# A change to a kernel

A Trainium2 kernel in raw Bass. Each change is traced through the code before it is run; then its result is given, and at the end why.

## The inputs

From the reference program:

~~~python
kernel_name = 'mk_adj_preln_d1_adj_r2_cc79fe'
_drawn_inputs = setup_inputs
def setup_inputs(seed: int=0):
    np.random.seed(seed)
    _w = jnp.asarray
    def _rec_inputs():
        import jax
        import jax.numpy as jnp
        _gk = jax.random.key(seed)
        x = -0.0002928 + 1 * jax.random.normal(jax.random.fold_in(_gk, 1), (64, 128, 128), jnp.float32)
        _a = jax.random.bernoulli(jax.random.fold_in(_gk, 2), 0.0625, (64, 128, 128))
        adj = _a.astype(jnp.int32)
        return (x, adj)
    x, adj = _rec_inputs()
    def _L0_gnn_setup():
        import jax, jax.numpy as jnp
        import numpy as np
        OUT = 128
        NUM_LAYERS = 3
        def _gru_cell(inp, h, w_ih, w_hh, b_ih, b_hh):
            gi = inp @ w_ih.T + b_ih
            gh = h @ w_hh.T + b_hh
            i_r, i_z, i_n = jnp.split(gi, 3, axis=-1)
            h_r, h_z, h_n = jnp.split(gh, 3, axis=-1)
            r = jax.nn.sigmoid(i_r + h_r)
            z = jax.nn.sigmoid(i_z + h_z)
            n = jnp.tanh(i_n + r * h_n)
            return (1.0 - z) * n + z * h
        key = jax.random.key(seed)
        ks = jax.random.split(key, 8)
        B, N, D = (32, 256, 128)
        x = jax.random.normal(ks[0], (B, N, D), dtype=jnp.float32)
        adj = jax.random.randint(ks[1], (B, N, N), 0, 2, dtype=jnp.int32)
        s = 1.0 / np.sqrt(OUT)
        weight = jax.random.uniform(ks[2], (NUM_LAYERS, OUT, OUT), jnp.float32, -s, s)
        w_ih = jax.random.uniform(ks[3], (3 * OUT, OUT), jnp.float32, -s, s)
        w_hh = jax.random.uniform(ks[4], (3 * OUT, OUT), jnp.float32, -s, s)
        b_ih = jax.random.uniform(ks[5], (3 * OUT,), jnp.float32, -s, s)
        b_hh = jax.random.uniform(ks[6], (3 * OUT,), jnp.float32, -s, s)
        return {'x': x, 'adj': adj, 'weight': weight, 'w_ih': w_ih, 'w_hh': w_hh, 'b_ih': b_ih, 'b_hh': b_hh}
    _L0_gnn_all = _L0_gnn_setup()
    _L0_gnn_in = {k: v for k, v in _L0_gnn_all.items() if k in ('weight', 'w_ih', 'w_hh', 'b_ih', 'b_hh')}
    del _L0_gnn_all
    return {'x': x, 'adj': adj, 'L0_gnn_weight': _L0_gnn_in['weight'], 'L0_gnn_w_ih': _L0_gnn_in['w_ih'], 'L0_gnn_w_hh': _L0_gnn_in['w_hh'], 'L0_gnn_b_ih': _L0_gnn_in['b_ih'], 'L0_gnn_b_hh': _L0_gnn_in['b_hh']}
def setup_inputs(seed=0):
    import zlib
    import numpy as np
    out = dict(_drawn_inputs(seed))
    spreads = {}
    factors = {}
    for name, (base, spread) in spreads.items():
        noise = np.random.default_rng([zlib.crc32(name.encode()), seed]).standard_normal(out[name].shape)
        drawn = base * np.exp(spread * noise) if base else spread * noise
        out[name] = jnp.asarray(drawn.astype(out[name].dtype))
    for name, factor in factors.items():
        out[name] = (out[name] * factor).astype(out[name].dtype)
    return out
~~~

## The kernel

This version passes the check below.

~~~python
from contextlib import ExitStack
import concourse.bass as bass
from concourse import mybir
def gnn_residual_kernel(nc, x, adj, weight, w_ih, w_hh, b_ih, b_hh, out):
    f32, f32r, bf16, i32 = mybir.dt.float32, mybir.dt.float32r, mybir.dt.bfloat16, mybir.dt.int32
    ALU = mybir.AluOpType
    ACT = mybir.ActivationFunctionType
    B, N, D = x.shape
    L = weight.shape[0]
    P = 128
    assert N == P and D == P and L == 3
    PER = 4
    COLS = PER * N
    GROUPS = B // PER
    EPS = 1e-5
    order = [(0, 0), (0, 1), (0, 2), (1, 0), (1, 1), (0, 3), (2, 0), (1, 2), (2, 1)]
    for i in range(4, GROUPS - 2):
        order += [(l, i - l) for l in range(L)]
    F = GROUPS - 1
    order += [(0, F - 1), (1, F - 2), (0, F), (2, F - 3), (1, F - 1), (1, F), (2, F - 2), (2, F - 1), (2, F)]
    STEPS = len(order)
    at = {s: n for n, s in enumerate(order)}
    assert STEPS == L * GROUPS
    def transpose_slot(n):
        l, g = order[n]
        made = at[(l - 1, g)] if l else max(g - 3, -2)
        return max(n - 2, made + 2)
    def aggregate_slot(n):
        return max(transpose_slot(n) if order[n][0] else 0, n - 1)
    FIRST = 3 * L + 2
    RING = 3
    PERIOD = 2 * L
    ROUNDS = (STEPS - 10 - FIRST) // PERIOD
    AFTER = FIRST + ROUNDS * PERIOD
    LAST = STEPS + 2
    x_v = x.rearrange("b n d -> n b d")
    adj_v = adj.rearrange("b s t -> s b t")
    out_v = out.rearrange("b n d -> n b d")
    ctx = ExitStack()
    with ctx:
        def sb(name, shape, dt=f32):
            return ctx.enter_context(nc.sbuf_tensor(name, shape, dt))
        def sem(name):
            return ctx.enter_context(nc.semaphore(name))
        def layer_sems(name):
            return [sem(f"{name}_{l}") for l in range(L)]
        x_all = sb("x_all", [P, B * D])
        mask_all = sb("mask_all", [P, B * N])
        adj_raw = [sb(f"adj_raw{p}", [P, PER, N], i32) for p in range(2)]
        out_rows = [sb(f"out_rows{p}", [P, PER, D]) for p in range(2)]
        ident = sb("ident", [P, P])
        w_nat = sb("w_nat", [P, L, P])
        wih_nat = sb("wih_nat", [P, 3, P])
        whh_nat = sb("whh_nat", [P, 3, P])
        wT = sb("wT", [P, L, P])
        wihT = sb("wihT", [P, 3 * P])
        v_hi = [sb(f"v_hi{l}", [P, 3 * P], f32r) for l in range(L)]
        v_lo = [sb(f"v_lo{l}", [P, 3 * P], f32r) for l in range(L)]
        whh_hi = sb("whh_hi", [P, 3 * P], f32r)
        whh_lo = sb("whh_lo", [P, 3 * P], f32r)
        bi = sb("bi", [P, 3])
        bh = sb("bh", [P, 3])
        b_rz = sb("b_rz", [P, 2])
        half_power = sb("half_power", [P, PER])
        minus_mean = [sb(f"minus_mean{p}", [P, PER]) for p in range(2)]
        warm = sb("warm", [P, PER])
        stats = [sb(f"stats{p}", [P, PER, 6]) for p in range(2)]
        mean_var = [sb(f"mean_var{p}", [P, PER, 2]) for p in range(2)]
        var_eps = [sb(f"var_eps{p}", [P, PER]) for p in range(2)]
        rstd = [sb(f"rstd{p}", [P, PER]) for p in range(2)]
        relu_nat = [sb(f"relu_nat{p}", [P, COLS]) for p in range(2)]
        nat = [sb(f"nat{k}", [P, COLS]) for k in range(RING)]
        nat_rest = [sb(f"nat_rest{k}", [P, COLS]) for k in range(RING)]
        nat_last = [sb(f"nat_last{k}", [P, COLS], bf16) for k in range(RING)]
        g_hi = [sb(f"g_hi{k}", [P, COLS], f32r) for k in range(RING)]
        g_lo = [sb(f"g_lo{k}", [P, COLS], f32r) for k in range(RING)]
        r_sb = [sb(f"r{k}", [P, COLS]) for k in range(RING)]
        z_sb = [sb(f"z{k}", [P, COLS]) for k in range(RING)]
        rh = [sb(f"rh{k}", [P, COLS]) for k in range(RING)]
        n_sb = [sb(f"n{k}", [P, COLS]) for k in range(RING)]
        zd = [sb(f"zd{k}", [P, COLS]) for k in range(RING)]
        h = [[sb(f"h{l}_{p}", [P, COLS]) for p in range(2)] for l in range(L + 1)]
        h_hi = [[sb(f"h_hi{l}_{p}", [P, COLS], f32r) for p in range(2)] for l in range(L)]
        h_lo = [[sb(f"h_lo{l}_{p}", [P, COLS], f32r) for p in range(2)] for l in range(L)]
        h_spare = sb("h_spare", [P, COLS])
        def bank(name):
            return ctx.enter_context(nc.psum_tensor(name, [P, COLS], f32))
        ps_t = [bank("ps_t0"), bank("ps_t1")]
        ps_out, ps_g, ps_hn, ps_r, ps_in, ps_z = (bank(f"ps_{b}") for b in ("out", "g", "hn", "r", "in", "z"))
        ps_whhT, ps_wihT, ps_wT, ps_v = ps_hn, ps_r, ps_in, [ps_z, ps_out, ps_out]
        x_loaded = [sem(f"x_loaded{p}") for p in range(2)]
        adj_loaded = [sem(f"adj_loaded{p}") for p in range(2)]
        stored = [sem(f"stored{p}") for p in range(2)]
        final_stored = sem("final_stored")
        w_loaded, wih_loaded, whh_loaded, b_loaded = sem("w_loaded"), sem("wih_loaded"), sem("whh_loaded"), sem("b_loaded")
        ident_zero, ident_ready, power_ready = sem("ident_zero"), sem("ident_ready"), sem("power_ready")
        wT_made, wihT_made, whhT_made, v_made = sem("wT_made"), sem("wihT_made"), sem("whhT_made"), sem("v_made")
        wT_ready, wihT_ready, bias_ready = sem("wT_ready"), sem("wihT_ready"), sem("bias_ready")
        weights_hi, weights_lo = sem("weights_hi"), sem("weights_lo")
        bn_done, stats_done, var_done, rstd_done = sem("bn_done"), sem("stats_done"), sem("var_done"), sem("rstd_done")
        mean_negated, centred, relu_done, h0_done = sem("mean_negated"), sem("centred"), sem("relu_done"), sem("h0_done")
        mask_done, early_mask_done = sem("mask_done"), sem("early_mask_done")
        transposed = layer_sems("transposed")
        nat_done = layer_sems("nat_done")
        rest_done, last_done = layer_sems("rest_done"), layer_sems("last_done")
        h_hi_done, h_lo_done = layer_sems("h_hi_done"), layer_sems("h_lo_done")
        aggregated = layer_sems("aggregated")
        g_hi_done, g_lo_done = layer_sems("g_hi_done"), layer_sems("g_lo_done")
        hn_made, r_made, in_made, z_made = (layer_sems(s) for s in ("hn_made", "r_made", "in_made", "z_made"))
        r_done, z_done, rh_done, pre_done = (layer_sems(s) for s in ("r_done", "z_done", "rh_done", "pre_done"))
        n_done, diff_done, zd_done, h_done = (layer_sems(s) for s in ("n_done", "diff_done", "zd_done", "h_done"))
        out_transposed, out_ready = sem("out_transposed"), sem("out_ready")
        rows_copied, late_out_ready = sem("rows_copied"), sem("late_out_ready")
        class Step:
            def __init__(self, n, it):
                self.n, self.l, self.g0 = n, *order[n]
                self.it = it
                self.g = self.g0 + 2 * it
                self.parity = self.g0 % 2
                self.pair = self.g0 // 2 + it
                self.in_loop = not isinstance(it, int)
                self.ring = n % RING
            def user(self):
                return [Step(self.n - RING, self.it)] if self.n >= RING else []
            def before(self):
                return Step(self.n - 1, self.it) if self.n else None
        def prepared(s, it, stage, when):
            def time(n):
                if n == s:
                    return "own"
                return "early" if stage == "transpose" and aggregate_slot(n) == s else "late"
            slot_of = transpose_slot if stage == "transpose" else aggregate_slot
            return [Step(n, it) for n in range(max(s - 3, 0), min(s + 6, STEPS)) if slot_of(n) == s and time(n) == when]
        def transposed_before(st):
            return Step(st.n - 2, st.it) if st.n >= 2 else None
        def upper(a):
            return a.bitcast(bf16).rearrange("p (c half) -> p c half", half=2)[:, :, 1]
        def in_parts(st):
            return st.l > 0 and aggregate_slot(st.n) > transpose_slot(st.n)
        def parts_before(st):
            return st.g - len([g for g in range(st.g0) if not in_parts(Step(at[(st.l, g)], 0))])
        def first_steps(s, it, lead, done):
            n = s + lead
            return [Step(n, it)] if n < STEPS and order[n][0] == 0 and order[n][1] >= done else []
        def run_slots(eng, slot):
            for s in range(FIRST):
                slot(s, 0)
            with eng.Fori(0, ROUNDS) as it:
                for s in range(FIRST, FIRST + PERIOD):
                    slot(s, it)
            for s in range(AFTER, LAST):
                slot(s, 0)
        SPARE = [(1, 2), (2, F)]
        def state(l, st):
            return h_spare if (l, st.g0) in SPARE and not st.in_loop else h[l][st.parity]
        def gates(s, it):
            return [Step(s, it)] if 0 <= s < STEPS else []
        def soon(st):
            return not st.in_loop and any(user.l == st.l + 1 and user.g0 == st.g0
                                          for user in prepared(st.n + 2, 0, "transpose", "early"))
        FINAL = Step(STEPS - 1, 0)
        HALVES = [slice(k * COLS // 2, (k + 1) * COLS // 2) for k in range(2)]
        Z_BANKS, OUT_BANKS = [ps_z, ps_g], [ps_hn, ps_in]
        final_rows = relu_nat[0]
        EARLY = [Step(at[(0, g)], 0) for g in range(3)]
        V_MADE = {0: 1, 3: 2}
        V_TAKEN = {2: 1, 4: 2}
        def wait_for_mask(eng, g):
            if isinstance(g, int) and g in (1, 2):
                eng.wait_ge(early_mask_done, g)
            else:
                eng.wait_ge(mask_done, g + 1)
        block = ctx.enter_context(nc.Block())
        @block.sync
        def _(sp):
            def load_x(g, p):
                sp.dma_start(x_all[:, bass.ts(g, COLS)].rearrange("n (b d) -> n b d", d=D),
                             x_v[:, bass.ts(g, PER), :]).then_inc(x_loaded[p], 16)
            def load_adj(g, p):
                sp.dma_start(adj_raw[p][:, :, :], adj_v[:, bass.ts(g, PER), :]).then_inc(adj_loaded[p], 16)
            def load_after(g, p):
                sp.wait_ge(stats_done, g + 1)
                wait_for_mask(sp, g)
                load_x(g + 2, p)
                load_adj(g + 2, p)
            def store(g, p):
                sp.wait_ge(out_ready, g + 1)
                store_rows(g, p)
            def store_rows(g, p):
                sp.dma_start(out_v[:, bass.ts(g, PER), :], out_rows[p][:, :, :]).then_inc(stored[p], 16)
            STORES_BEHIND = 4
            load_x(0, 0)
            sp.dma_start(w_nat[:, :, :], weight.rearrange("l d e -> d l e")).then_inc(w_loaded, 16)
            load_adj(0, 0)
            load_x(1, 1)
            load_adj(1, 1)
            with nc.allow_non_contiguous_dma(reason="columns of biases"):
                sp.dma_start(bi[:, :], b_ih.rearrange("(c p) -> p c", p=P)).then_inc(b_loaded, 16)
                sp.dma_start(bh[:, :], b_hh.rearrange("(c p) -> p c", p=P)).then_inc(b_loaded, 16)
            for g in range(STORES_BEHIND):
                load_after(g, g % 2)
            with sp.Fori(0, (GROUPS - 2 - STORES_BEHIND) // 2) as it:
                for p in range(2):
                    load_after(2 * it + (STORES_BEHIND + p), p)
                    store(2 * it + p, p)
            for g in range(GROUPS - 2 - STORES_BEHIND, F - 2):
                store(g, g % 2)
            for k, g in enumerate((F - 2, F - 1)):
                sp.wait_ge(late_out_ready, k + 1)
                store_rows(g, g % 2)
            sp.wait_ge(out_ready, F)
            sp.dma_start(out_v[:, F * PER:, :],
                         final_rows[:, :].rearrange("n (b d) -> n b d", d=D)).then_inc(final_stored, 16)
            sp.wait_ge(stored[0], 16 * (GROUPS // 2))
            sp.wait_ge(stored[1], 16 * (GROUPS // 2 - 1))
            sp.wait_ge(final_stored, 16)
        @block.gpsimd
        def _(pool):
            pool.memset(ident[:, :], 0.0).then_inc(ident_zero, 1)
            pool.memset(half_power[:, :], -0.5).then_inc(power_ready, 1)
            pool.wait_ge(ident_zero, 1)
            pool.affine_select(out=ident[:, :], in_=ident[:, :], compare_op=ALU.not_equal, fill=1.0, base=0,
                               pattern=[[-1, P]], channel_multiplier=1).then_inc(ident_ready, 1)
            pool.wait_ge(power_ready, 1)
            def inverse_deviation(st):
                pool.wait_ge(var_done, st.g + 1)
                pool.tensor_tensor(rstd[st.parity][:, :], var_eps[st.parity][:, :], half_power[:, :], ALU.pow) \
                    .then_inc(rstd_done, 1)
            def first_state(st):
                pool.wait_ge(h_lo_done[0], st.g + 1)
                if st.g0 >= 2 or st.in_loop:
                    pool.wait_ge(diff_done[0], st.g - 1)
                pool.tensor_tensor(h[0][st.parity][:, :], h_hi[0][st.parity][:, :].bitcast(f32),
                                   h_lo[0][st.parity][:, :].bitcast(f32), ALU.add).then_inc(h0_done, 1)
            def difference(st):
                pool.wait_ge(n_done[st.l], st.g + 1)
                if st.l == 0:
                    pool.wait_ge(h0_done, st.g + 1)
                for last in st.user():
                    pool.wait_ge(h_done[last.l], last.g + 1)
                pool.tensor_tensor(zd[st.ring][:, :], state(st.l, st)[:, :], n_sb[st.ring][:, :], ALU.subtract) \
                    .then_inc(diff_done[st.l], 1)
            def update(st):
                pool.wait_ge(z_done[st.l], st.g + 1)
                pool.wait_ge(diff_done[st.l], st.g + 1)
                pool.tensor_tensor(zd[st.ring][:, :], z_sb[st.ring][:, :], zd[st.ring][:, :], ALU.mult) \
                    .then_inc(zd_done[st.l], 1)
            def state_lo(st):
                pool.wait_ge(h_hi_done[st.l + 1], st.g + 1)
                pool.tensor_tensor(h_lo[st.l + 1][st.parity][:, :], state(st.l + 1, st)[:, :],
                                   h_hi[st.l + 1][st.parity][:, :].bitcast(f32), ALU.subtract) \
                    .then_inc(h_lo_done[st.l + 1], 1)
            def mask(st):
                pool.wait_ge(adj_loaded[st.parity], 16 * (st.pair + 1))
                pool.tensor_scalar(mask_all[:, bass.ts(st.g, COLS)],
                                   adj_raw[st.parity][:, :, :].rearrange("s b t -> s (b t)"),
                                   0, 0, ALU.is_equal, ALU.is_equal).then_inc(early_mask_done, 1)
            def state_last(st):
                pool.wait_ge(rest_done[st.l], parts_before(st) + 1)
                pool.tensor_tensor(nat_last[st.ring][:, :], nat_rest[st.ring][:, :], upper(nat_rest[st.ring][:, :]),
                                  ALU.subtract).then_inc(last_done[st.l], 1)
            def late_residual(st):
                pool.wait_ge(rows_copied, st.g - (F - 3))
                rows = out_rows[st.parity][:, :, :].rearrange("n b d -> n (b d)")
                pool.tensor_tensor(rows, rows, x_all[:, bass.ts(st.g, COLS)], ALU.add).then_inc(late_out_ready, 1)
            def slot(s, it):
                if s == 0:
                    inverse_deviation(EARLY[0])
                    inverse_deviation(EARLY[1])
                    mask(EARLY[1])
                    mask(EARLY[2])
                    inverse_deviation(EARLY[2])
                for st in prepared(s - 1, it, "transpose", "late") if s else []:
                    if in_parts(st):
                        state_last(st)
                made = [st for st in gates(s - 2, it) if st.l < L - 1]
                for st in gates(s - 1, it):
                    if st.n != FINAL.n:
                        difference(st)
                        for new in made:
                            if soon(new):
                                state_lo(new)
                        update(st)
                for new in made:
                    if not soon(new):
                        state_lo(new)
                if s in (FINAL.n, FINAL.n + 1):
                    late_residual(Step(s - 2, it))
                for when in ("own", "early", "late"):
                    for st in prepared(s, it, "transpose", when):
                        if st.l == 0:
                            first_state(st)
                for st in first_steps(s, it, 4, 3):
                    inverse_deviation(st)
            run_slots(pool, slot)
        @block.scalar
        def _(act):
            act.dma_start(whh_nat[:, :, :], w_hh.rearrange("(c p) e -> p c e", p=P)).then_inc(whh_loaded, 16)
            act.dma_start(wih_nat[:, :, :], w_ih.rearrange("(c p) e -> p c e", p=P)).then_inc(wih_loaded, 16)
            act.wait_ge(power_ready, 1)
            act.activation(warm[:, :], half_power[:, :], ACT.Sigmoid)
            act.wait_ge(whhT_made, 1)
            act.copy(whh_hi[:, :], ps_whhT[:, 0:3 * P]).then_inc(weights_hi, 1)
            act.wait_ge(wT_made, 1)
            act.copy(wT[:, :, :].rearrange("p l d -> p (l d)"), ps_wT[:, 0:L * P]).then_inc(wT_ready, 1)
            act.wait_ge(wihT_made, 1)
            act.copy(wihT[:, :], ps_wihT[:, 0:3 * P]).then_inc(wihT_ready, 1)
            def v_part_hi(l):
                act.wait_ge(v_made, l + 1)
                act.copy(v_hi[l][:, :], ps_v[l][:, 0:3 * P]).then_inc(weights_hi, 1)
            def centre(st):
                act.wait_ge(mean_negated, st.g)
                if st.g0 >= 2:
                    act.wait_ge(aggregated[0], st.g - 1)
                    act.wait_ge(transposed[0], st.g - 1)
                for b in range(PER):
                    ins = act.activation(relu_nat[st.parity][:, b * D:(b + 1) * D],
                                         x_all[:, st.g * COLS + b * D:st.g * COLS + (b + 1) * D], ACT.Relu,
                                         bias=minus_mean[st.parity][:, b:b + 1])
                ins.then_inc(centred, 1)
            def take_transposed(st):
                act.wait_ge(transposed[st.l], st.g + 1)
                if st.l == 0:
                    if st.g0 >= 2 or st.in_loop:
                        act.wait_ge(z_made[0], st.g - 1)
                        act.wait_ge(h0_done, st.g - 1)
                    act.copy(h_hi[0][st.parity][:, :], ps_t[st.n % 2][:, :]).then_inc(h_hi_done[0], 1)
                else:
                    for last in st.user():
                        act.wait_ge(aggregated[last.l], last.g + 1)
                    act.copy(nat[st.ring][:, :], ps_t[st.n % 2][:, :]).then_inc(nat_done[st.l], 1)
            def aggregate_hi(st):
                act.wait_ge(aggregated[st.l], st.g + 1)
                for last in st.user():
                    act.wait_ge(z_made[last.l], last.g + 1)
                act.copy(g_hi[st.ring][:, :], ps_g[:, :]).then_inc(g_hi_done[st.l], 1)
            def reset_gate(st):
                act.wait_ge(r_made[st.l], st.g + 1)
                for last in st.user():
                    act.wait_ge(rh_done[last.l], last.g + 1)
                act.activation(r_sb[st.ring][:, :], ps_r[:, :], ACT.Sigmoid, bias=b_rz[:, 0:1]).then_inc(r_done[st.l], 1)
            def update_gate(st):
                act.wait_ge(z_made[st.l], st.g + 1)
                for last in st.user():
                    act.wait_ge(zd_done[last.l], last.g + 1)
                act.activation(z_sb[st.ring][:, :], ps_z[:, :], ACT.Sigmoid, bias=b_rz[:, 1:2]).then_inc(z_done[st.l], 1)
            def final_update_gate(st):
                for k, cols in enumerate(HALVES):
                    act.wait_ge(z_made[st.l], st.g + 1 + k)
                    act.activation(z_sb[st.ring][:, cols], Z_BANKS[k][:, cols], ACT.Sigmoid, bias=b_rz[:, 1:2]) \
                        .then_inc(z_done[st.l], 1)
            def copy_rows(st):
                act.wait_ge(out_transposed, st.g + 1)
                act.wait_ge(stored[st.parity], 16 * st.pair)
                act.copy(out_rows[st.parity][:, :, :].rearrange("n b d -> n (b d)"), ps_out[:, :]).then_inc(rows_copied, 1)
            def candidate(st):
                act.wait_ge(pre_done[st.l], st.g + 1)
                for last in st.user():
                    act.wait_ge(h_done[last.l], last.g + 1)
                act.activation(n_sb[st.ring][:, :], rh[st.ring][:, :], ACT.Tanh, bias=bi[:, 2:3]).then_inc(n_done[st.l], 1)
            def final_candidate(st):
                for k, cols in enumerate(HALVES):
                    act.wait_ge(pre_done[st.l], st.g + 1 + k)
                    act.activation(n_sb[st.ring][:, cols], rh[st.ring][:, cols], ACT.Tanh, bias=bi[:, 2:3]) \
                        .then_inc(n_done[st.l], 1)
            def state_hi(st):
                act.wait_ge(h_done[st.l], st.g + 1)
                if st.g0 >= 2 or st.in_loop:
                    act.wait_ge(z_made[st.l + 1], st.g - 1)
                act.copy(h_hi[st.l + 1][st.parity][:, :], state(st.l + 1, st)[:, :]).then_inc(h_hi_done[st.l + 1], 1)
            def slot(s, it):
                for when in ("own", "early"):
                    for st in prepared(s, it, "transpose", when):
                        if s or when == "own":
                            take_transposed(st)
                for st in gates(s - 2, it):
                    if soon(st):
                        state_hi(st)
                for st in gates(s - 1, it):
                    if st.n == FINAL.n:
                        final_update_gate(st)
                    else:
                        update_gate(st)
                for st in prepared(s, it, "aggregate", "own"):
                    aggregate_hi(st)
                if s == 0:
                    v_part_hi(0)
                    centre(EARLY[1])
                    act.wait_ge(bias_ready, 1)
                for st in gates(s, it):
                    reset_gate(st)
                if s in (FINAL.n, FINAL.n + 1):
                    copy_rows(Step(s - 2, it))
                if s == 0:
                    for st in prepared(s, it, "transpose", "early"):
                        take_transposed(st)
                for st in prepared(s, it, "transpose", "late"):
                    take_transposed(st)
                for st in prepared(s, it, "aggregate", "late"):
                    aggregate_hi(st)
                if s == 0:
                    centre(EARLY[2])
                for st in gates(s, it):
                    if st.n == FINAL.n:
                        final_candidate(st)
                    else:
                        candidate(st)
                for st in gates(s - 1, it):
                    if st.l < L - 1 and not soon(st):
                        state_hi(st)
                if s in V_TAKEN:
                    v_part_hi(V_TAKEN[s])
            run_slots(act, slot)
        @block.vector
        def _(dve):
            def row_statistics(st):
                dve.wait_ge(x_loaded[st.parity], 16 * (st.pair + 1))
                for b in range(PER):
                    ins = dve.bn_stats(stats[st.parity][:, b, :], x_all[:, bass.ds(st.g * COLS + b * D, D)])
                ins.then_inc(bn_done, 1)
            def mask(st):
                dve.wait_ge(adj_loaded[st.parity], 16 * (st.pair + 1))
                if st.in_loop:
                    dve.wait_ge(bn_done, st.g + 1)
                dve.tensor_scalar(mask_all[:, bass.ts(st.g, COLS)],
                                  adj_raw[st.parity][:, :, :].rearrange("s b t -> s (b t)"),
                                  0, None, ALU.not_equal) \
                    .then_inc(mask_done, 3 if not st.in_loop and st.g == 3 else 1)
            def aggregate_statistics(st):
                if not st.in_loop:
                    dve.wait_ge(bn_done, st.g + 1)
                for b in range(PER):
                    ins = dve.bn_aggr(mean_var[st.parity][:, b, :], stats[st.parity][:, b, :])
                ins.then_inc(stats_done, 1)
                dve.wait_ge(stats_done, st.g + 1)
                dve.tensor_scalar(var_eps[st.parity][:, :], mean_var[st.parity][:, :, 1], EPS, None, ALU.add) \
                    .then_inc(var_done, 1)
            def negate_mean(st):
                dve.tensor_scalar(minus_mean[st.parity][:, :], mean_var[st.parity][:, :, 0], -1.0, None, ALU.mult) \
                    .then_inc(mean_negated, 1)
            def centre(st):
                if st.g0 >= 2 or st.in_loop:
                    dve.wait_ge(aggregated[0], st.g - 1)
                    dve.wait_ge(transposed[0], st.g - 1)
                for b in range(PER):
                    ins = dve.tensor_scalar(relu_nat[st.parity][:, b * D:(b + 1) * D],
                                            x_all[:, bass.ds(st.g * COLS + b * D, D)],
                                            mean_var[st.parity][:, b, 0:1], 0.0, ALU.subtract, ALU.max)
                ins.then_inc(centred, 1)
            def scale(st):
                rows = relu_nat[st.parity][:, :].rearrange("n (b d) -> n b d", d=D)
                dve.wait_ge(centred, st.g + 1)
                dve.wait_ge(rstd_done, st.g + 1)
                dve.tensor_tensor(rows, rows, rstd[st.parity][:, :].unsqueeze(2).broadcast_to([P, PER, D]), ALU.mult) \
                    .then_inc(relu_done, 1)
            def state_rest(st):
                dve.wait_ge(nat_done[st.l], st.g + 1)
                for last in st.user():
                    dve.wait_ge(aggregated[last.l], last.g + 1)
                dve.tensor_tensor(nat_rest[st.ring][:, :], nat[st.ring][:, :], upper(nat[st.ring][:, :]), ALU.subtract) \
                    .then_inc(rest_done[st.l], 1)
            def first_state_lo(st):
                dve.wait_ge(h_hi_done[0], st.g + 1)
                if st.g0 >= 2 or st.in_loop:
                    dve.wait_ge(h0_done, st.g - 1)
                dve.tensor_tensor(h_lo[0][st.parity][:, :], ps_t[st.n % 2][:, :], h_hi[0][st.parity][:, :].bitcast(f32),
                                  ALU.subtract).then_inc(h_lo_done[0], 1)
            def aggregate_lo(st):
                dve.wait_ge(g_hi_done[st.l], st.g + 1)
                dve.tensor_tensor(g_lo[st.ring][:, :], ps_g[:, :], g_hi[st.ring][:, :].bitcast(f32), ALU.subtract) \
                    .then_inc(g_lo_done[st.l], 1)
            def reset_product(st):
                dve.wait_ge(hn_made[st.l], st.g + 1)
                dve.wait_ge(r_done[st.l], st.g + 1)
                for last in st.user():
                    dve.wait_ge(n_done[last.l], last.g + 1)
                dve.scalar_tensor_tensor(out=rh[st.ring][:, :], in0=ps_hn[:, :], scalar=bh[:, 2:3], in1=r_sb[st.ring][:, :],
                                         op0=ALU.add, op1=ALU.mult).then_inc(rh_done[st.l], 1)
            def candidate_input(st):
                dve.wait_ge(in_made[st.l], st.g + 1)
                dve.wait_ge(rh_done[st.l], st.g + 1)
                dve.tensor_tensor(rh[st.ring][:, :], ps_in[:, :], rh[st.ring][:, :], ALU.add).then_inc(pre_done[st.l], 1)
            def new_state(st):
                dve.wait_ge(zd_done[st.l], st.g + 1)
                if st.l < L - 1 and st.g0 >= 2 and not st.in_loop and (st.l + 1, st.g0) not in SPARE:
                    dve.wait_ge(diff_done[st.l + 1], st.g - 1)
                dve.tensor_tensor(state(st.l + 1, st)[:, :], n_sb[st.ring][:, :], zd[st.ring][:, :], ALU.add) \
                    .then_inc(h_done[st.l], 1)
            def final_candidate_input(st):
                dve.wait_ge(in_made[st.l], st.g + 1)
                dve.wait_ge(rh_done[st.l], st.g + 1)
                for cols in HALVES:
                    dve.tensor_tensor(rh[st.ring][:, cols], ps_in[:, cols], rh[st.ring][:, cols], ALU.add) \
                        .then_inc(pre_done[st.l], 1)
            def final_new_state(st):
                z, n, d = z_sb[st.ring], n_sb[st.ring], zd[st.ring]
                for k, cols in enumerate(HALVES):
                    dve.wait_ge(n_done[st.l], st.g + 1 + k)
                    dve.tensor_tensor(d[:, cols], state(st.l, st)[:, cols], n[:, cols], ALU.subtract) \
                        .then_inc(diff_done[st.l], 1)
                for k, cols in enumerate(HALVES):
                    dve.wait_ge(diff_done[st.l], st.g + 1 + k)
                    dve.wait_ge(z_done[st.l], st.g + 1 + k)
                    dve.tensor_tensor(d[:, cols], z[:, cols], d[:, cols], ALU.mult).then_inc(zd_done[st.l], 1)
                for k, cols in enumerate(HALVES):
                    dve.wait_ge(zd_done[st.l], st.g + 1 + k)
                    dve.tensor_tensor(h[L][st.parity][:, cols], n[:, cols], d[:, cols], ALU.add) \
                        .then_inc(h_done[st.l], 1)
            def final_residual(st):
                for k, cols in enumerate(HALVES):
                    dve.wait_ge(out_transposed, st.g + 1 + k)
                    dve.tensor_tensor(final_rows[:, cols], OUT_BANKS[k][:, cols],
                                      x_all[:, st.g * COLS + cols.start:st.g * COLS + cols.stop], ALU.add) \
                        .then_inc(out_ready, 1)
            def residual(st):
                dve.wait_ge(out_transposed, st.g + 1)
                if st.g0 >= 2 or st.in_loop:
                    dve.wait_ge(stored[st.parity], 16 * st.pair)
                dve.tensor_tensor(out_rows[st.parity][:, :, :].rearrange("n b d -> n (b d)"), ps_out[:, :],
                                  x_all[:, bass.ts(st.g, COLS)], ALU.add).then_inc(out_ready, 1)
            row_statistics(EARLY[0])
            aggregate_statistics(EARLY[0])
            centre(EARLY[0])
            mask(EARLY[0])
            scale(EARLY[0])
            dve.wait_ge(weights_hi, 1)
            dve.tensor_tensor(whh_lo[:, :], ps_whhT[:, 0:3 * P], whh_hi[:, :].bitcast(f32), ALU.subtract) \
                .then_inc(weights_lo, 1)
            row_statistics(EARLY[1])
            def v_part_lo(l):
                dve.wait_ge(weights_hi, l + 2)
                dve.tensor_tensor(v_lo[l][:, :], ps_v[l][:, 0:3 * P], v_hi[l][:, :].bitcast(f32), ALU.subtract) \
                    .then_inc(weights_lo, 1)
            def slot(s, it):
                def first_states_lo(when):
                    for st in prepared(s, it, "transpose", when):
                        if st.l == 0:
                            first_state_lo(st)
                first_states_lo("own")
                if s == 0:
                    aggregate_statistics(EARLY[1])
                    negate_mean(EARLY[1])
                for st in prepared(s, it, "aggregate", "own"):
                    aggregate_lo(st)
                if s == 0:
                    v_part_lo(0)
                    dve.wait_ge(b_loaded, 32)
                    dve.tensor_tensor(b_rz[:, :], bi[:, 0:2], bh[:, 0:2], ALU.add).then_inc(bias_ready, 1)
                    scale(EARLY[1])
                    row_statistics(EARLY[2])
                for st in first_steps(s, it, 4, 3):
                    row_statistics(st)
                    mask(st)
                    aggregate_statistics(st)
                for st in first_steps(s, it, 3, 3):
                    centre(st)
                    scale(st)
                for st in gates(s, it):
                    reset_product(st)
                first_states_lo("early")
                if s == 0:
                    aggregate_statistics(EARLY[2])
                    negate_mean(EARLY[2])
                for st in gates(s, it):
                    if st.n == FINAL.n:
                        final_candidate_input(st)
                    else:
                        candidate_input(st)
                for st in gates(s - 1, it):
                    if soon(st):
                        new_state(st)
                for st in prepared(s, it, "aggregate", "late"):
                    aggregate_lo(st)
                if s == 0:
                    scale(EARLY[2])
                first_states_lo("late")
                for st in prepared(s, it, "transpose", "late"):
                    if in_parts(st):
                        state_rest(st)
                for st in gates(s - 1, it):
                    if st.n == FINAL.n:
                        final_new_state(st)
                    elif not soon(st):
                        new_state(st)
                for st in gates(s - 2, it):
                    if st.n == FINAL.n:
                        final_residual(st)
                    elif st.l == L - 1 and s < FINAL.n:
                        residual(st)
                if s in V_TAKEN:
                    v_part_lo(V_TAKEN[s])
            run_slots(dve, slot)
        @block.tensor
        def _(pe):
            def transpose4(dst, src):
                for b in range(PER):
                    ins = pe.transpose(dst[:, b * P:(b + 1) * P], src[:, b * P:(b + 1) * P], ident[:, :])
                return ins
            def transpose_state(st):
                if st.l == 0:
                    src = relu_nat[st.parity]
                    pe.wait_ge(relu_done, st.g + 1)
                else:
                    src = state(st.l, st)
                    pe.wait_ge(h_done[st.l - 1], st.g + 1)
                last = transposed_before(st)
                if last and last.l == 0:
                    pe.wait_ge(h_lo_done[0], last.g + 1)
                elif last:
                    pe.wait_ge(nat_done[last.l], last.g + 1)
                transpose4(ps_t[st.n % 2], src).then_inc(transposed[st.l], 1)
            def transpose_out(st):
                pe.wait_ge(h_done[L - 1], st.g + 1)
                if st.n == FINAL.n - 1:
                    pe.wait_ge(rows_copied, 1)
                elif st.g0 or st.in_loop:
                    pe.wait_ge(out_ready, st.g)
                transpose4(ps_out, h[L][st.parity]).then_inc(out_transposed, 1)
            def final_transpose_out(st):
                for k, cols in enumerate(HALVES):
                    pe.wait_ge(h_done[L - 1], st.g + 1 + k)
                    for b in range(cols.start, cols.stop, P):
                        ins = pe.transpose(OUT_BANKS[k][:, b:b + P], h[L][st.parity][:, b:b + P], ident[:, :])
                    ins.then_inc(out_transposed, 1)
            def aggregate(st):
                if st.l == 0:
                    rows = relu_nat[st.parity]
                    pe.wait_ge(relu_done, st.g + 1)
                    wait_for_mask(pe, st.g)
                else:
                    rows = nat[st.ring]
                    pe.wait_ge(nat_done[st.l], st.g + 1)
                last = st.before()
                if last:
                    pe.wait_ge(g_lo_done[last.l], last.g + 1)
                if in_parts(st):
                    pe.wait_ge(last_done[st.l], parts_before(st) + 1)
                    parts = [upper(rows[:, :]), upper(nat_rest[st.ring][:, :]), nat_last[st.ring][:, :]]
                    mask = upper(mask_all[:, bass.ts(st.g, COLS)])
                    for b in range(PER):
                        cols = slice(b * P, (b + 1) * P)
                        for i, part in enumerate(parts):
                            ins = pe.matmul(ps_g[:, cols], part[:, cols], mask[:, cols], start=i == 0, stop=i == 2)
                    ins.then_inc(aggregated[st.l], 1)
                    return
                for b in range(PER):
                    cols = slice(b * P, (b + 1) * P)
                    ins = pe.matmul(ps_g[:, cols], rows[:, cols], mask_all[:, bass.ds(st.g * COLS + b * N, N)],
                                    start=True, stop=True)
                ins.then_inc(aggregated[st.l], 1)
            def product(ps, w_hi, w_lo, gate, a_hi, a_lo, start, stop, cols=slice(0, COLS)):
                rows = slice(gate * P, (gate + 1) * P)
                pe.matmul(ps[:, cols], w_hi[:, rows], a_hi[:, cols], start=start, stop=False)
                pe.matmul(ps[:, cols], w_hi[:, rows], a_lo[:, cols], start=False, stop=False)
                return pe.matmul(ps[:, cols], w_lo[:, rows], a_hi[:, cols], start=False, stop=stop)
            def state_part(st, ps, gate, stop, **part):
                return product(ps, whh_hi, whh_lo, gate, h_hi[st.l][st.parity], h_lo[st.l][st.parity], True, stop, **part)
            def aggregate_part(st, ps, gate, start, **part):
                return product(ps, v_hi[st.l], v_lo[st.l], gate, g_hi[st.ring], g_lo[st.ring], start, True, **part)
            def hidden_candidate(st):
                pe.wait_ge(h_hi_done[st.l], st.g + 1)
                pe.wait_ge(h_lo_done[st.l], st.g + 1)
                last = st.before()
                if last:
                    pe.wait_ge(rh_done[last.l], last.g + 1)
                state_part(st, ps_hn, 2, True).then_inc(hn_made[st.l], 1)
            def reset(st):
                pe.wait_ge(h_hi_done[st.l], st.g + 1)
                pe.wait_ge(h_lo_done[st.l], st.g + 1)
                last = st.before()
                if last:
                    pe.wait_ge(r_done[last.l], last.g + 1)
                state_part(st, ps_r, 0, False)
                pe.wait_ge(g_hi_done[st.l], st.g + 1)
                pe.wait_ge(g_lo_done[st.l], st.g + 1)
                if st.g0 == 0 and not st.in_loop:
                    pe.wait_ge(weights_lo, st.l + 2)
                aggregate_part(st, ps_r, 0, False).then_inc(r_made[st.l], 1)
            def input_candidate(st):
                last = st.before()
                if last:
                    pe.wait_ge(pre_done[last.l], last.g + 1)
                aggregate_part(st, ps_in, 2, True).then_inc(in_made[st.l], 1)
            def update(st):
                last = st.before()
                if last:
                    pe.wait_ge(z_done[last.l], last.g + 1)
                for ps, cols in zip(Z_BANKS, HALVES) if st.n == FINAL.n else [(ps_z, slice(0, COLS))]:
                    state_part(st, ps, 1, False, cols=cols)
                    aggregate_part(st, ps, 1, False, cols=cols).then_inc(z_made[st.l], 1)
            def keep_busy(n):
                for _ in range(n):
                    pe.matmul(ps_g[:, 0:P], ident[:, :], ident[:, :], start=True, stop=True)
            pe.wait_ge(ident_ready, 1)
            keep_busy(8)
            pe.wait_ge(whh_loaded, 16)
            for c in range(3):
                ins = pe.transpose(ps_whhT[:, c * P:(c + 1) * P], whh_nat[:, c, :], ident[:, :])
            ins.then_inc(whhT_made, 1)
            pe.wait_ge(w_loaded, 16)
            for l in range(L):
                ins = pe.transpose(ps_wT[:, l * P:(l + 1) * P], w_nat[:, l, :], ident[:, :])
            ins.then_inc(wT_made, 1)
            pe.wait_ge(wih_loaded, 16)
            for c in range(3):
                ins = pe.transpose(ps_wihT[:, c * P:(c + 1) * P], wih_nat[:, c, :], ident[:, :])
            ins.then_inc(wihT_made, 1)
            def make_v(l):
                if l == 0:
                    pe.wait_ge(wT_ready, 1)
                    pe.wait_ge(wihT_ready, 1)
                if l == 2:
                    pe.wait_ge(weights_lo, 3)
                pe.matmul(ps_v[l][:, 0:3 * P], wT[:, l, :], wihT[:, :], start=True, stop=True).then_inc(v_made, 1)
            def slot(s, it):
                def transposes(when):
                    for st in prepared(s, it, "transpose", when):
                        transpose_state(st)
                def aggregates(when):
                    for st in prepared(s, it, "aggregate", when):
                        aggregate(st)
                transposes("own")
                if s == 0:
                    aggregates("own")
                    make_v(0)
                    pe.wait_ge(weights_lo, 1)
                if s != FINAL.n:
                    for st in gates(s, it):
                        hidden_candidate(st)
                if s:
                    aggregates("own")
                    transposes("early")
                for st in gates(s, it):
                    reset(st)
                if s == FINAL.n:
                    hidden_candidate(FINAL)
                    transpose_out(Step(s - 2, it))
                if s == 0:
                    input_candidate(EARLY[0])
                    transposes("early")
                transposes("late")
                for st in gates(s - 2, it):
                    if st.n == FINAL.n:
                        final_transpose_out(st)
                    elif st.l == L - 1 and s != FINAL.n:
                        transpose_out(st)
                if s:
                    for st in gates(s, it):
                        input_candidate(st)
                aggregates("late")
                for st in gates(s, it):
                    update(st)
                if s in V_MADE:
                    make_v(V_MADE[s])
            run_slots(pe, slot)
_INS = ["x", "adj", "L0_gnn_weight", "L0_gnn_w_ih", "L0_gnn_w_hh", "L0_gnn_b_ih", "L0_gnn_b_hh"]
_OUTS = [((64, 128, 128), "float32")]
def kernel(**inputs):
    import numpy as _np
    import concourse.bacc as _bacc
    from concourse import mybir as _mybir
    from concourse.bass_utils import run_bass_kernel_spmd as _run
    nc = _bacc.Bacc("TRN2", target_bir_lowering=False, num_devices=1)
    arrays, args = {}, []
    for name in _INS:
        a = _np.ascontiguousarray(inputs[name])
        arrays[f"in_{name}_dram"] = a
        args.append(nc.dram_tensor(f"in_{name}_dram", a.shape, _mybir.dt.from_np(a.dtype), kind="ExternalInput").ap())
    for i, (shape, dtype) in enumerate(_OUTS):
        dt = _mybir.dt.from_np(_np.dtype(dtype))
        args.append(nc.dram_tensor(f"out_{i}_dram", shape, dt, kind="ExternalOutput").ap())
    gnn_residual_kernel(nc, *args)
    r = _run(nc, [arrays], core_ids=[0])
    return r.results[0]["out_0_dram"]
~~~

## The check

Each version is built for the chip and then run in the instruction-level simulator with its race detector on. The run must end, and the outputs must be finite and agree with the reference within bounds. A version can fail by a data race, a semaphore race, a deadlock, NaN or inf, wrong values, a read of memory that it has not written, or a refusal by the build. The simulator fills memory that was never written with NaN and refuses most reads of bytes that still belong to an earlier tile. The race detector takes semaphore waits and drains, with what follows from them, as order. Queue order serves between TensorE's matmuls and transposes, except in the row-tile case below; on another engine it does not order a compute instruction's write after an earlier compute instruction's read, whatever the distance. It also counts as data races, when nothing orders them, two engines on one PSUM bank and 32-partition quadrant, reads included; two matmuls from different row tiles of one tiling mode into one bank and quadrant; and two Pool instructions in which different Q7 cores both read or both write the same 16 partitions, the cores being counted from each operand's start partition. A wait on an engine's compute instruction covers its earlier compute instructions. Most reads of SBUF or PSUM bytes last written under another tensor's name are refused, padding included.

## Change 1, to the kernel above

~~~diff
--- before.py
+++ after.py
@@ -226,12 +226,6 @@
                 pool.wait_ge(var_done, st.g + 1)
                 pool.tensor_tensor(rstd[st.parity][:, :], var_eps[st.parity][:, :], half_power[:, :], ALU.pow) \
                     .then_inc(rstd_done, 1)
-            def first_state(st):
-                pool.wait_ge(h_lo_done[0], st.g + 1)
-                if st.g0 >= 2 or st.in_loop:
-                    pool.wait_ge(diff_done[0], st.g - 1)
-                pool.tensor_tensor(h[0][st.parity][:, :], h_hi[0][st.parity][:, :].bitcast(f32),
-                                   h_lo[0][st.parity][:, :].bitcast(f32), ALU.add).then_inc(h0_done, 1)
             def difference(st):
                 pool.wait_ge(n_done[st.l], st.g + 1)
                 if st.l == 0:
@@ -286,10 +280,6 @@
                         state_lo(new)
                 if s in (FINAL.n, FINAL.n + 1):
                     late_residual(Step(s - 2, it))
-                for when in ("own", "early", "late"):
-                    for st in prepared(s, it, "transpose", when):
-                        if st.l == 0:
-                            first_state(st)
                 for st in first_steps(s, it, 4, 3):
                     inverse_deviation(st)
             run_slots(pool, slot)
@@ -323,12 +313,16 @@
                 if st.l == 0:
                     if st.g0 >= 2 or st.in_loop:
                         act.wait_ge(z_made[0], st.g - 1)
-                        act.wait_ge(h0_done, st.g - 1)
                     act.copy(h_hi[0][st.parity][:, :], ps_t[st.n % 2][:, :]).then_inc(h_hi_done[0], 1)
+                    first_state(st)
                 else:
                     for last in st.user():
                         act.wait_ge(aggregated[last.l], last.g + 1)
                     act.copy(nat[st.ring][:, :], ps_t[st.n % 2][:, :]).then_inc(nat_done[st.l], 1)
+            def first_state(st):
+                if st.g0 >= 2 or st.in_loop:
+                    act.wait_ge(diff_done[0], st.g - 1)
+                act.copy(h[0][st.parity][:, :], ps_t[st.n % 2][:, :]).then_inc(h0_done, 1)
             def aggregate_hi(st):
                 act.wait_ge(aggregated[st.l], st.g + 1)
                 for last in st.user():
@@ -460,10 +454,8 @@
                 dve.tensor_tensor(nat_rest[st.ring][:, :], nat[st.ring][:, :], upper(nat[st.ring][:, :]), ALU.subtract) \
                     .then_inc(rest_done[st.l], 1)
             def first_state_lo(st):
-                dve.wait_ge(h_hi_done[0], st.g + 1)
-                if st.g0 >= 2 or st.in_loop:
-                    dve.wait_ge(h0_done, st.g - 1)
-                dve.tensor_tensor(h_lo[0][st.parity][:, :], ps_t[st.n % 2][:, :], h_hi[0][st.parity][:, :].bitcast(f32),
+                dve.wait_ge(h0_done, st.g + 1)
+                dve.tensor_tensor(h_lo[0][st.parity][:, :], h[0][st.parity][:, :], h_hi[0][st.parity][:, :].bitcast(f32),
                                   ALU.subtract).then_inc(h_lo_done[0], 1)
             def aggregate_lo(st):
                 dve.wait_ge(g_hi_done[st.l], st.g + 1)
@@ -605,7 +597,7 @@
                     pe.wait_ge(h_done[st.l - 1], st.g + 1)
                 last = transposed_before(st)
                 if last and last.l == 0:
-                    pe.wait_ge(h_lo_done[0], last.g + 1)
+                    pe.wait_ge(h0_done, last.g + 1)
                 elif last:
                     pe.wait_ge(nat_done[last.l], last.g + 1)
                 transpose4(ps_t[st.n % 2], src).then_inc(transposed[st.l], 1)
~~~

### Trace

1. The diff, hunk by hunk.
- Pool: `first_state` is deleted. It read `h_hi[0]` and `h_lo[0]`, wrote `h[0][p]`, waited on `h_lo_done[0]` and `diff_done[0]`, and incremented `h0_done`. Its calls in Pool's `slot` go too.
- ScalarE: `take_transposed` loses `wait_ge(h0_done, st.g - 1)` and gains a call to a new `first_state`, which waits `diff_done[0] >= g-1`, copies `ps_t[n % 2]` to `h[0][p]` and increments `h0_done`.
- VectorE: `first_state_lo` waits `h0_done >= g+1` in place of `h_hi_done[0] >= g+1` and `h0_done >= g-1`, and reads `h[0][p]` instead of `ps_t`.
- TensorE: `transpose_state`, for a layer-0 predecessor in the same `ps_t` bank, waits `h0_done` instead of `h_lo_done[0]`.

2. Legality and values. The new copy reads PSUM and writes fp32 SBUF on ScalarE, which the PSUM page of the Trainium skill allows that engine. The VectorE subtract now has two SBUF fp32 inputs, both [128, 512] from partition 0, so both start in one quadrant. `h[0]` becomes the transposed value itself instead of `h_hi + h_lo`, and `h_lo` is still that value minus `h_hi`. No buffer is added. ScalarE's `first_state` is defined after `take_transposed` but before `run_slots(act, slot)`, so the name is bound at the call. Values hold.

3. First reads of `h[0]`. Pool's `difference` for layer 0 has `pool.wait_ge(h0_done, st.g + 1)`, and VectorE's `first_state_lo` has `dve.wait_ge(h0_done, st.g + 1)`. Only ScalarE increments `h0_done` now, once per group in group order, so the count g+1 means group g. The `h_hi` copy precedes it on ScalarE, and a wait on an engine's compute instruction covers its earlier compute instructions, so VectorE's read of `h_hi` is ordered too.

4. Could ScalarE overwrite `h_hi[0][p]` of group g-2 while VectorE still reads it, now that the `h0_done` wait is gone? Remaining: `act.wait_ge(z_made[0], st.g - 1)`. TensorE's `update` for g-2 follows `hidden_candidate`, which waited `h_lo_done[0] >= g-1`. For g=2 the chain is VectorE subtract for group 0, `h_lo_done[0]` = 1, TensorE, `z_made[0]` = 1, ScalarE. TensorE's own reads of `h_hi` end in `update`, before its last product. Pool no longer reads `h_hi[0]`. Closed by the `z_made` wait.

5. Overwriting `h[0][p]`. Old readers are Pool's `difference(g-2)`, closed by `act.wait_ge(diff_done[0], st.g - 1)`, and VectorE's subtract for g-2, closed by step 4's chain. Layer-0 state is never in `SPARE = [(1, 2), (2, F)]`, and transposes read `state` only for l > 0. The earlier ScalarE write precedes Pool's waited read, so the two writes are ordered as well.

6. Overwriting `h_lo[0][p]`. Readers are TensorE's products only, since Pool's `first_state` went. VectorE waits `h0_done >= g+1`; ScalarE reached that increment after `z_made[0] >= g-1`, so TensorE is finished with group g-2. The dropped `h0_done >= g-1` wait guarded Pool's old read, which no longer exists.

7. PSUM `ps_t`. VectorE no longer touches it for layer 0. Both remaining reads are ScalarE copies, and `pe.wait_ge(h0_done, last.g + 1)` covers the second and, through it, the first. Steps n and n-2 share a bank: n=2 waits `h0_done >= 1`, n=4 waits `h0_done >= 3`, n=7 waits `h0_done >= 4`. The `nat_done` branch stands for other layers. No other engine can meet TensorE in that bank.

8. Does ScalarE's new `diff_done` wait close a cycle? `order` starts (0,0), (0,1), (0,2), (1,0), (1,1), (0,3), (2,0), (1,2), (2,1), (0,4). Slots for layer 0:
- Groups 0 and 1: slot 0, no `diff_done` wait.
- Group 2, n=2: `max(0, 1)` = 1, and its aggregate slot is also 1, so it is "early", at the head of ScalarE's slot 1. It needs `diff_done[0] >= 1`.
- Group 3, n=5: slot 3, late, needs 2. Pool does `difference(1)` in slot 2.
- Group 4, n=9: slot 7, late, needs 3. Pool does n=2 in slot 3.

9. The tight case is group 2. Pool's slot 1 begins with `difference(0)`, needing `n_done[0] >= 1` (`candidate` at the end of ScalarE slot 0) and `h0_done >= 1` (ScalarE slot 0). It precedes `update(0)`, whose `z_done` comes only from `update_gate(0)` later in ScalarE slot 1, so that later wait is not in the path. Before it, Pool does the early masks, needing loads, and `inverse_deviation(EARLY[2])`, needing `var_done >= 3`. VectorE reaches that in slot 0 after the early `first_state_lo` of group 1, needing `h0_done >= 2`; ScalarE's slot-0 early take supplies it before its `candidate(0)`.

10. The same take needs `transposed[0] >= 3` and `z_made[0] >= 1`. TensorE's slot 1 does `hidden_candidate(1)` first, needing `h_lo_done[0] >= 2` and `rh_done[0] >= 1`, both from VectorE slot 0. Then the transpose needs `relu_done >= 3`: `scale(EARLY[2])` in VectorE slot 0, fed by `centre(EARLY[2])` in ScalarE slot 0 and Pool's `rstd_done`. All of these lie before ScalarE slot 1, so nothing loops back.

11. Loop and tail. FIRST = 11, PERIOD = 6, ROUNDS = (48-10-11)//6 = 4, AFTER = 35. At s=13, n=15 is (0,6): it waits for 5 differences, the fifth from n=9 in Pool slot 10. At s=16, n=18 is (0,7): it waits for 6, from n=12 in Pool slot 13. Later trips add 2 to each group. In the tail, (0,14) at n=39 is taken in slot 37 and needs 13, from n=33 in slot 34; (0,15) at n=41 is taken late in slot 39 and needs 14, from n=36 in slot 37. `final_new_state` increments `diff_done[2]`, not layer 0's. No cycle.

12. Does another Pool access depend on the removed `h_lo_done[0]` wait? `inverse_deviation` has `var_done`, which also covers VectorE's earlier `scale` reads of `rstd`; `state_lo` has `h_hi_done`; `update` has `z_done` and `diff_done`; `difference` has `n_done`, `h0_done` and `h_done`. Each carries its own wait. On TensorE, the lost `h_lo_done` wait in the transpose protected only `ps_t`; products have their own `h_lo_done` waits. `h0_done` and `diff_done[0]` each have one incrementing engine, and neither is cleared.

13. Weighing. No race, cycle, unwritten read or illegal operand was found. The riskiest new access is ScalarE's write to `h[0][p]` under two old readers; `act.wait_ge(diff_done[0], st.g - 1)` closes Pool's and `act.wait_ge(z_made[0], st.g - 1)` closes VectorE's. The early take of group 2 comes nearest to a deadlock and is resolved by Pool doing `difference` before `update`. The forecast is that the version passes.

Verdict before the run: it passes the check (chance of passing: 94 in 100).

### Result

The version passed the check.

## Why change 1 passed

A near version failed with a data race:

~~~text
PsumBankConflict: PSUM bank conflict (core 0): Activation READ(ps_t1) and the earlier DVE READ(ps_t1) both use PSUM bank 1, partitions 0-31, and nothing orders them: the earlier instruction is DVE instruction #110 and engine Activation is only synchronized with DVE instructions through #108.
Prior Instruction I-1258 : DVE TensorTensor wait:S[h_hi_done_0]>=5 out=[dt.float32r@h_lo0_0_set:[[512, 128], [1, 512]]] in=[dt.float32@ps_t1_set:[[512, 128], [1, 512]], dt.float32@h_hi0_0_set:[[512, 128], [1, 512]]] op=AluOpType.subtract  update:S[h_lo_done_0]++1
[cut]
~~~

From that version to this one:

~~~diff
--- before.py
+++ after.py
@@ -315,4 +315,5 @@
                         act.wait_ge(z_made[0], st.g - 1)
                     act.copy(h_hi[0][st.parity][:, :], ps_t[st.n % 2][:, :]).then_inc(h_hi_done[0], 1)
+                    first_state(st)
                 else:
                     for last in st.user():
@@ -320,5 +321,4 @@
                     act.copy(nat[st.ring][:, :], ps_t[st.n % 2][:, :]).then_inc(nat_done[st.l], 1)
             def first_state(st):
-                act.wait_ge(transposed[0], st.g + 1)
                 if st.g0 >= 2 or st.in_loop:
                     act.wait_ge(diff_done[0], st.g - 1)
@@ -403,8 +403,4 @@
                     if st.l < L - 1 and not soon(st):
                         state_hi(st)
-                for when in ("own", "early", "late"):
-                    for st in prepared(s, it, "transpose", when):
-                        if st.l == 0:
-                            first_state(st)
                 if s in V_TAKEN:
                     v_part_hi(V_TAKEN[s])
@@ -459,6 +455,6 @@
                     .then_inc(rest_done[st.l], 1)
             def first_state_lo(st):
-                dve.wait_ge(h_hi_done[0], st.g + 1)
-                dve.tensor_tensor(h_lo[0][st.parity][:, :], ps_t[st.n % 2][:, :], h_hi[0][st.parity][:, :].bitcast(f32),
+                dve.wait_ge(h0_done, st.g + 1)
+                dve.tensor_tensor(h_lo[0][st.parity][:, :], h[0][st.parity][:, :], h_hi[0][st.parity][:, :].bitcast(f32),
                                   ALU.subtract).then_inc(h_lo_done[0], 1)
             def aggregate_lo(st):
@@ -602,5 +598,4 @@
                 last = transposed_before(st)
                 if last and last.l == 0:
-                    pe.wait_ge(h_lo_done[0], last.g + 1)
                     pe.wait_ge(h0_done, last.g + 1)
                 elif last:
~~~

It holds because only ScalarE reads `ps_t` for a layer-0 step now. The easiest break was VectorE's subtract sharing that bank with the new state copy. It now takes `h[0][st.parity]`, behind `dve.wait_ge(h0_done, st.g + 1)`. That one wait covers both ScalarE copies, since a wait on an engine's compute instruction covers its earlier compute instructions.

The near version's message shows the danger. Its subtract waits for `h_hi_done_0` at 5, so it is group 4, step 9, bank `ps_t1`. The ScalarE read is likely group 4's `first_state`, then issued at the end of slot 7. VectorE's subtract comes after `candidate_input`, so ScalarE's `pre_done` wait does not cover it. `state_hi` gives no later wait either, because step 6 is (2, 0), a last-layer step.

The deciding rule is the check's: two engines on one PSUM bank and quadrant race, reads included. The PSUM page of the Trainium skill says such reads also collide on the chip.

Reuse of `h[0]` is closed by `act.wait_ge(diff_done[0], st.g - 1)` for Pool and `act.wait_ge(z_made[0], st.g - 1)` for VectorE.

The trace in hindsight. The forecast was right. Step 7 decided it: "VectorE no longer touches it for layer 0" is the property that the near version lacked. Steps 4 to 6 close the reuse of `h_hi[0]`, `h[0]` and `h_lo[0]`. Recounted: 4 loop rounds, AFTER 35, and group 15's need of 14 differences against step 36 in Pool's slot 37 all agree with the code. The pass settles, for the checker, the deadlock doubt of steps 8 to 11 and the reuse doubts. It shows nothing of a chip run, which was not run.

To carry over. When a copy of a PSUM bank is added on one engine, check every other engine that reads that bank for an order in both directions, reads included. Moving the other engine's read to the SBUF copy, behind the copy's semaphore, removes the conflict.
